# A change to a kernel

A Trainium2 kernel in raw Bass. Each change is traced through the code before it is run; then its result is given, and at the end why.

## The inputs

From the reference program:

~~~python
kernel_name = 'mk_macaron_d1_jaxref_r8_57b42b'
~~~

The reference program's inputs, by name, type and shape:

~~~text
L0_attn_x: float32 [32, 256, 128]
L0_attn_W_qk: float32 [128, 256]
L0_attn_b_qk: float32 [256]
L0_attn_W_v: float32 [128, 256]
L0_attn_b_v: float32 [256]
L0_attn_W_g: float32 [128, 256]
L0_attn_b_g: float32 [256]
L0_attn_W_o: float32 [256, 128]
L0_attn_b_o: float32 [128]
L0_ffn_Wfc_s: float32 [128, 512]
L0_ffn_bfc_s: float32 [512]
L0_ffn_Wproj_s: float32 [512, 128]
L0_ffn_bproj_s: float32 [128]
L0_ffn_Wr: float32 [128, 8]
L0_ffn_Wfc: float32 [8, 128, 512]
L0_ffn_bfc: float32 [8, 512]
L0_ffn_Wproj: float32 [8, 512, 128]
L0_ffn_bproj: float32 [8, 128]
~~~

## The kernel

This version passes the check below. Parts that the changes do not touch are left out, as marked.

~~~python
import math
from contextlib import ExitStack
import numpy as np
import concourse.bass as bass
from concourse import mybir
F32 = mybir.dt.float32
F32R = mybir.dt.float32r
U32 = mybir.dt.uint32
I32 = mybir.dt.int32
ALU = mybir.AluOpType
ACT = mybir.ActivationFunctionType
AX = mybir.AxisListType
ds = bass.ds
P = 128
SEQ = 256
TB = SEQ // P
HEADS, KD, VD = 16, 8, 16
VB = HEADS * VD
HID = 512
NE = 8
EX = NE + 1
JOB = 512
SUB = JOB // P
CH = HID // P
TOKENS = 32 * SEQ
SEQS = TOKENS // SEQ
BLOCKS = TOKENS // P
HALF = BLOCKS // 2
TILES = TOKENS // JOB
GRAIN = JOB // 2
MOST = TOKENS // 2 // GRAIN
PAIR_JOBS = NE // 2
HALF_JOBS = -(-(TOKENS // GRAIN + NE - 1) // 2)
ENTRIES = HALF_JOBS + PAIR_JOBS
JOBS = 2 * HALF_JOBS
LN_EPS = 1e-5
RMS_EPS = float(np.finfo(np.float32).eps)
DENOM_LO, DENOM_HI = 1.0, 50000.0
UP_RING, G_RING = 3, 8
PAIRS = HEADS // 2
QUADS, A_RING = HEADS // 4, 2
ROUTE, PLACE = 12, 42
HALF_TILES = TILES // 2
UP_SETS, STAGES = 3, 3
TURN_AT, SPLIT_AT = (3, 1), 4
COUNT_AT, PLACE_AT = (14, 5), (16, 7)
ROUTING_STEPS = ({12: 7, 13: 6, 15: 1, 17: 12, 18: 12, 19: 12}, {3: 5, 4: 8, 6: 1, 8: 18, 9: 18})
SHARED_FIRST = (TILES, 8)
BESIDE = (HALF_TILES, TILES - 2)
RESTORED = (14, 15, 8, 9, 10, 11, 12, 13)
LATE_SEQS, LATE_BY = 28, 4
# ... lines 52 to 58 stand in the diff
UP_ROW, UP_STRIDE = ROW + CH, ROW + 16
C_ID, C_BEFORE, C_IOTA = 0, P, 2 * P
C_LOWER = C_IOTA + NE
C_FULL = C_LOWER + NE * NE
C_EVEN = C_FULL + MOST
C_ENTRY = C_EVEN + PAIR_JOBS
C_END = C_ENTRY + 2 * ENTRIES
def job_order():
    shared = [("shared", t) for t in range(TILES)]
    pairs, whole = ([[("routed", HALF_JOBS * half + k) for k in ks] for half in range(2)]
                    for ks in (range(PAIR_JOBS), range(PAIR_JOBS, HALF_JOBS)))
    routed_order = []
    for half in range(2):
        for i, pair in enumerate(pairs[half]):
            routed_order += [pair] + whole[half][3 * i:3 * i + 3]
        routed_order += whole[half][3 * PAIR_JOBS:]
    jobs, routed_before, shared_before, sets_before = [], 0, 0, 0
    for layer in range(2):
        order = shared[:SHARED_FIRST[layer]] + routed_order + shared[SHARED_FIRST[layer]:]
        assert sorted(order) == sorted(shared + pairs[0] + whole[0] + pairs[1] + whole[1])
        for at, (kind, k) in enumerate(order):
            routed = kind == "routed"
            pair = routed and k % HALF_JOBS < PAIR_JOBS
            sets = range(sets_before, sets_before + (2 if pair else 1 if routed else 0))
            entry = ENTRIES * (k // HALF_JOBS) + (2 * (k % HALF_JOBS) if pair else k % HALF_JOBS + PAIR_JOBS)
            jobs.append({"n": len(jobs), "layer": layer, "routed": routed, "k": k, "half": k // HALF_JOBS if routed else None,
                         "first": at == 0, "last": at == len(order) - 1, "ordinal": routed_before if routed else shared_before,
                         "pair": pair, "sets": sets, "entry": entry})
            routed_before += routed
            shared_before += not routed
            sets_before += len(sets)
    return jobs
def set_users(jobs):
    return {s: (job, i) for job in jobs for i, s in enumerate(job["sets"])}
def down_schedule(jobs):
    users, slots, last = set_users(jobs), {}, -1
    for s, (job, i) in sorted(users.items()):
        free = users[s - 2][0]["n"] + 2 if s >= 2 else 0
        at = min(max(job["n"], free, last + (i > 0)), job["n"] + 1)
        assert at >= free
        slots.setdefault(at, []).append(s)
        last = at
    return slots
def ffn_programs(nc, m):
    keep, pb, sem = m["keep"], m["bank"], m["sem"]
    stats = [keep(f"stats{i}", [P, SUB, 6]) for i in range(2)]
    mv = [keep(f"mv{i}", [P, SUB, 2]) for i in range(2)]
    veps, rstd = keep("veps", [P, SUB]), [keep(f"rstd{i}", [P, SUB]) for i in range(2)]
    shifted = [keep(f"shifted{i}", [P, SUB]) for i in range(2)]
    logits = keep("logits", [P, HALF, NE])
    gap, egap1 = keep("gap", [P, BLOCKS]), keep("egap1", [P, BLOCKS])
    best = [keep(f"best{i}", [P, HALF]) for i in range(2)]
    number, total, counts = keep("number", [P, HALF]), keep("total", [P, NE]), keep("counts", [P, NE])
    parts_of, start, end = (keep(n, [P, 2, NE]) for n in ("parts_of", "start", "end"))
    first_slot, whole_slots, shift = (keep(n, [P, NE]) for n in ("first_slot", "whole_slots", "shift"))
    pairs, above = keep("pairs", [P, 2, NE, NE]), keep("above", [P, PAIR_JOBS])
    pad, over, slot_f = keep("pad", [P, 1]), keep("over", [P, ENTRIES]), keep("slot_f", [P, BLOCKS])
    expert, table = keep("expert", [P, ENTRIES]), keep("table", [P, 2 * ENTRIES], I32)
    mv_late, rstd_late = keep("mv_late", [P, BLOCKS, 2]), keep("rstd_late", [P, BLOCKS])
    veps_late, shifted_late = keep("veps_late", [P, TB]), keep("shifted_late", [P, HALF])
    stats_late = keep("stats_late", [P, TB, 6])
    logits_late, xf_late = keep("logits_late", [P, BLOCKS, NE]), keep("xf_late", [P, TB * P])
    m["region"] = -(-nc.sbuf_base // 32) * 32
    sb = m["placed"]("ffn", m["region"])
    jobs = job_order()
    of_layer = [[job for job in jobs if job["layer"] == layer] for layer in range(2)]
    routed_jobs = [job for job in jobs if job["routed"]]
    users, down_slots = set_users(jobs), down_schedule(jobs)
    x, up_shared, down_hi, down_lo, ident = m["x"], m["up_shared"], m["down_hi"], m["down_lo"], m["ident"][:]
# ... lines 128 to 136 left out
    before = const[:, C_BEFORE:C_BEFORE + P]
# ... lines 138 to 151 left out
    y_ps, t_ps, b_ps = pb(3), pb(4), pb(5)
# ... lines 153 to 180 left out
    STATS = 2 * SUB
# ... lines 182 to 198 left out
    def gathers(layer, half):
        first = BLOCKS * (2 * layer + half)
        return range(first, first + BLOCKS)
# ... lines 202 to 205 left out
    def sync_load(sp):
        sp.dma_start(x[:, 0:2 * SUB, :], m["x_dram"][:, 0:2 * SUB, :]).then_inc(loaded_x[0], 16)
        sp.dma_start(ident, m["ident_dram"]).then_inc(loaded_small, 16)
# ... lines 209 to 274 left out
    def turn_rows(pe, layer, t):
# ... lines 276 to 283 left out
        bank = t_ps if in_head and t % 2 == 0 else turn_ps
        for j in range(SUB):
            last = pe.transpose(bank[:, j * P:(j + 1) * P], xn_rows(SUB * t + j), ident)
# ... lines 287 to 334 left out
    def late_turn(pe, b):
# ... lines 336 to 339 left out
        for j in range(TB):
            last = pe.transpose(late_ps[:, j * P:(j + 1) * P], late_rows(s, j), ident)
        last.then_inc(late_turned, 1)
    def late_score(pe, b):
# ... lines 344 to 368 left out
    def tensor_jobs(pe, layer):
        def turn(job):
# ... lines 371 to 374 left out
            for j in range(SUB):
                rows = xj[job["ordinal"] % 2][:, j, :] if job["routed"] else xn_rows(SUB * job["k"] + j)
                last = pe.transpose(t_ps[:, j * P:(j + 1) * P], rows, ident)
# ... lines 378 to 414 left out
        def back(job):
            pe.wait_ge(y_taken, job["n"] + 1)
            if not job["first"]:
                earlier = jobs[job["n"] - 1]
                pe.wait_ge(rows_done if earlier["routed"] else x_updated, earlier["ordinal"] + 1)
            for j in range(SUB):
                last = pe.transpose(b_ps[:, j * P:(j + 1) * P], y_sb[:, j * P:(j + 1) * P], ident)
# ... lines 422 to 440 left out
    def take_turned(act, layer, t):
# ... lines 442 to 447 left out
        act.activation(xf[t % 2 if in_head else 1][:], t_ps if in_head and t % 2 == 0 else turn_ps, ACT.Copy).then_inc(xf_done, 1)
# ... lines 449 to 488 left out
    def scalar_jobs(act, layer):
        def take_x(job):
# ... lines 491 to 494 left out
            act.activation(x_hi[:], t_ps, ACT.Copy).then_inc(x_hi_done, 1)
# ... lines 496 to 522 left out
        def take_y(job):
# ... lines 524 to 527 left out
            if not job["first"]:
# ... lines 529 to 770 left out
    def late_vector(dve, b, p):
# ... lines 772 to 792 left out
        if (b, p) in LATE_STEPS:
            routing = late_routing.setdefault(2, choose_and_place(dve, 2))
            for _ in range(LATE_STEPS[b, p]):
# ... lines 796 to 826 left out
    def vector_jobs(dve, layer, meanwhile):
        def split_x(job):
            n = job["n"]
            dve.wait_ge(x_hi_done, n + 1)
            dve.tensor_tensor(x_lo[:], t_ps, x_hi[:].bitcast(F32), ALU.subtract).then_inc(x_lo_done, 1)
# ... lines 832 to 898 left out
        rows = slice(q % 2 * HALF, (q % 2 + 1) * HALF)
        pool.wait_ge(gap_done, q + 1)
        pool.tensor_tensor(egap[:, rows], euler[:, rows], gap[:, rows], ALU.pow).then_inc(egap_done, 1)
    def late_pool(pool, b, place):
        s = late_seq(b + 1)
        if b >= LATE_SCATTER and place:
            at = LATE_EACH * (b - LATE_SCATTER) + (place - 1) * LATE_EACH // 2
            scatter_rows(pool, 2, range(at, at + LATE_EACH // 2))
        if place == 2 and s is not None:
            pool.wait_ge(late_stats, 2 * TB * (s + 1))
            pool.tensor_tensor(veps_late[:], mv_late[:, TB * s:TB * s + TB, 1], eps[:, 0:TB], ALU.add).then_inc(late_var, 1)
            pool.wait_ge(late_var, s + 1)
            pool.tensor_tensor(rstd_late[:, TB * s:TB * s + TB], veps_late[:], half_neg[:, 0:TB], ALU.pow).then_inc(late_rstd, 1)
    def pool_gather(pool, k):
        layer, half = k // (2 * BLOCKS), k // BLOCKS % 2
        pool.wait_ge(y_stored, 16 * (JOBS * layer + HALF_JOBS * (half + 1)))
        if k >= G_RING:
            pool.wait_ge(combined, k - G_RING + 1)
        pool.indirect_dma_start(ring[:, k % G_RING, :], None, m["y_slot_rows"][half], slots_of(half, k % BLOCKS))\
            .then_inc(gathered[k % G_RING], 16)
    return {"sync_load": sync_load, "sync_jobs": sync_jobs, "sync_store": sync_store, "sync_end": sync_end,
            "tensor_route": tensor_route, "tensor_jobs": tensor_jobs, "scalar_route": scalar_route, "scalar_jobs": scalar_jobs,
            "vector_preset": vector_preset, "vector_route": vector_route, "vector_gates": vector_gates, "combine": combine,
            "vector_jobs": vector_jobs, "pool_route": pool_route, "pool_scatter": pool_scatter, "pool_gather": pool_gather,
            "gathers": gathers, "late_turn": late_turn, "late_score": late_score, "late_place": late_place, "late_cleared": late_cleared,
            "late_placed": late_placed, "late_take": late_take, "late_vector": late_vector, "late_stats_of": late_stats_of, "late_pool": late_pool,
            "vector_resume": vector_resume}
def retention_programs(nc, m, late):
    sb, pb = m["placed"]("ret", m["region"]), m["bank"]
    def sem(n):
        return m["sem"]("ret_" + n)
    seqs = SEQS
    x, ident = m["x"], m["ident"][:]
    mask = sb("mask", [P, 2 * P])
    decay = sb("decay", [P, 2, SEQ])
    wqk_hi = sb("wqk_hi", [P, 2 * P], F32R)
    wqk_lo = sb("wqk_lo", [P, 2 * P], F32R)
    wvg_hi = sb("wvg_hi", [P, 2 * VB], F32R)
    wvg_lo = sb("wvg_lo", [P, 2 * VB], F32R)
    wo = sb("wo", [P, VB // P, P])
    bvg = sb("bvg", [P, 2 * VB])
    bo = sb("bo", [P, P])
    f = sb("f", [P, 2, SEQ])
    sums = sb("sums", [P, SEQ])
    bqk = sb("bqk", [P, 2])
    pick = sb("pick", [P, 32 + QUADS - 1])
    eps = sb("eps", [P, TB])
    half_neg = sb("half_neg", [P, TB])
    power = sb("power", [P, TB * HEADS])
    v = [sb(f"v{i}", [P, TB, PAIRS, 3, VD]) for i in range(2)]
    parts = sb("parts", [P, 2, 2, SEQ], F32R)
    x_hi = [sb(f"x_hi{i}", [P, SEQ], F32R) for i in range(2)]
    x_lo = [sb(f"x_lo{i}", [P, SEQ], F32R) for i in range(2)]
    r_turned = sb("r_turned", [P, TB * VB])
    w_qk, w_vg = sums, f[:].rearrange("p k t -> p (k t)")
    xn = sb("xn", [P, TB, P])
    carrier = sb("carrier", [P, 1])
    stats = sb("stats", [P, TB, 6])
    mv = sb("mv", [P, TB, 2])
    veps = sb("veps", [P, TB])
    rstd = sb("rstd", [P, TB])
    qk = [sb(f"qk{i}", [P, QUADS, 2, SEQ], F32R) for i in range(2)]
    gates = [sb(f"gates{i}", [P, TB, VB]) for i in range(2)]
    masked = [sb(f"masked{i}", [P, 4, CAUSAL]) for i in range(QUADS)]
    absed = [sb(f"absed{i}", [P, 4, CAUSAL]) for i in range(A_RING)]
    r_sb = [sb(f"r_sb{i}", [P, TB * VB]) for i in range(2)]
    square = sb("square", [P, TB * VB])
    denom = sb("denom", [P, TB * HEADS])
    ssum = sb("ssum", [P, TB * HEADS])
# ... lines 968 to 973 stand in the diff
    stats_step, var_eps, rstd_done, xn_done = sem("stats_step"), sem("var_eps"), sem("rstd_done"), sem("xn_done")
    bias_added = sem("bias_added")
    xn_turned, x_hi_done, x_lo_done = sem("xn_turned"), sem("x_hi_done"), sem("x_lo_done")
    qk_projected, v_projected, g_projected = sem("qk_projected"), sem("v_projected"), sem("g_projected")
    f_done, hi_done, lo_done = sem("f_done"), sem("hi_done"), sem("lo_done")
    qk_spread, qk_loaded = sem("qk_spread"), sem("qk_loaded")
    v_done, g_done = sem("v_done"), sem("g_done")
    scored, mask_done, off_done, mixed = sem("scored"), sem("mask_done"), sem("off_done"), sem("mixed")
    abs_done, summed = sem("abs_done"), sem("summed")
    sums_taken, sums_turned = sem("sums_taken"), sem("sums_turned")
    r_evicted, r_back, r_taken, square_done = sem("r_evicted"), sem("r_back"), sem("r_taken"), sem("square_done")
    norm_step, root_done, r_gated, norm_applied = sem("norm_step"), sem("root_done"), sem("r_gated"), sem("norm_applied")
    gated_turned, gated_t_done, out_done, x_updated = sem("gated_turned"), sem("gated_t_done"), sem("out_done"), m["ret_updated"]
    jobs_over = 16 * JOBS
    STATS, NORM = 2 * TB, 4
    def first(b):
        return b == 0
    def after(b, n):
        return b > n
    def before_end(b, n):
        return b < seqs - n
    def sync_load(sp):
        for dst, src in ((w_qk[:], m["w_qk_dram"]), (w_vg, m["w_vg_dram"]), (bqk[:], m["b_qk_dram"]),
                         (decay[:].rearrange("p k t -> p (k t)"), m["decay_dram"]),
                         (bvg[:], m["b_vg_dram"].partition_broadcast(P)), (mask[:], m["mask_dram"]),
                         (wo[:], m["w_o_dram"]), (bo[:], m["b_o_dram"].partition_broadcast(P))):
            sp.dma_start(dst, src).then_inc(loaded, 16)
    def sync(sp):
        def spread(b, par):
            sp.wait_ge(lo_done, b + 1)
            if not first(b):
                sp.wait_ge(qk_loaded, 16 * b)
            for copy in range(4):
                src = parts[:].bitcast(F32).rearrange("p k h t -> p (k h) t")
                of_q, of_k = copy // 2, 2 + copy % 2
                sp.dma_start(m["qk_copies"][:, copy], src[:, of_q:of_k + 1:of_k - of_q, :]).then_inc(qk_spread, 16)
            sp.wait_ge(qk_spread, 64 * (b + 1))
            if after(b, 1):
                sp.wait_ge(scored, PAIRS * (b - 1))
            sp.dma_start(qk[par][:].bitcast(F32).rearrange("p g k t -> p g (k t)"), m["qk_rows"]).then_inc(qk_loaded, 16)
        for b in range(seqs):
            spread(b, b % 2)
    def tensor(pe):
        def turn(b):
            pe.wait_ge(xn_done, TB * (b + 1))
            if isinstance(b, int) and b == 1:
                pe.wait_ge(g_done, 1)
            elif not first(b):
                pe.wait_ge(g_done, b - 1)
            for j in range(TB):
                last = pe.transpose(p_ps[:, 0, j * P:(j + 1) * P], xn[:, j, :], ident)
            last.then_inc(xn_turned, 1)
        def project_qk(b, par):
            pe.wait_ge(x_lo_done, b + 1)
            for k in range(2):
                cols = slice(k * P, (k + 1) * P)
                pe.matmul(p_ps[:, k, :], wqk_hi[:, cols], x_hi[par][:], start=True, stop=False)
                pe.matmul(p_ps[:, k, :], wqk_hi[:, cols], x_lo[par][:], start=False, stop=False)
                last = pe.matmul(p_ps[:, k, :], wqk_lo[:, cols], x_hi[par][:], start=False, stop=True)
            last.then_inc(qk_projected, 1)
        def project_rows(par, cols, done):
            for j in range(TB):
                hi, lo = (part[par][:, j * P:(j + 1) * P] for part in (x_hi, x_lo))
                pe.matmul(p_ps[:, j, :], hi, wvg_hi[:, cols], start=True, stop=False)
                pe.matmul(p_ps[:, j, :], hi, wvg_lo[:, cols], start=False, stop=False)
                last = pe.matmul(p_ps[:, j, :], lo, wvg_hi[:, cols], start=False, stop=True)
            last.then_inc(done, 1)
        def project_v(b, par):
            if first(b):
                pe.wait_ge(f_done, 1)
            elif before_end(b, 1):
                pe.wait_ge(f_done, b + 2)
            else:
                pe.wait_ge(g_done, b)
            project_rows(par, slice(0, VB), v_projected)
        def project_g(b, par):
            pe.wait_ge(v_done, b + 1)
            project_rows(par, slice(VB, 2 * VB), g_projected)
        def scores(b, par, p):
            if p == 0:
                pe.wait_ge(qk_loaded, 16 * (b + 1))
            if not first(b) or p >= 2:
                pe.wait_ge(off_done, PAIRS * b + p - 1)
            for block_of_k in (1, 0):
                for i in range(2):
                    g, j = (2 * p + i) // 4, (2 * p + i) % 4
                    rows = slice(32 * j, 32 * j + 32)
                    q, k = qk[par][rows, g, 0, block_of_k * P:SEQ], qk[par][rows, g, 1, block_of_k * P:(block_of_k + 1) * P]
                    out = s_ps[:, p % 2, i, P:SEQ] if block_of_k else s_ps[:, p % 2, i, SEQ:2 * SEQ]
                    last = pe.matmul(out, k, q, start=True, stop=True)
            last.then_inc(scored, 1)
        def mix(b, par, half, i):
            if i == 0:
                pe.wait_ge(off_done, PAIRS * b + 4 * half + 4)
                if half == 0:
                    pe.wait_ge(v_done, b + 1)
                    if not first(b):
                        pe.wait_ge(r_evicted, b)
                    late["late_cleared"](pe, b)
            base = half * SEQ
            for j in range(TB):
                for quarter in range(4):
                    p = 4 * half + quarter
                    rows = slice(32 * quarter, 32 * quarter + 32)
                    values = v[par][:, j, p, i:i + 2, :].rearrange("p a d -> p (a d)")
                    scores_of = masked[p // 2][:, 2 * (p % 2) + i, :]
                    src = scores_of[:, 0:P] if j else scores_of[:, P:3 * P]
                    last = pe.matmul(r_ps[rows, base + j * P:base + SEQ], values, src,
                                     start=(i == 0 and j == 0), stop=(i == 1 and j == 1))
            if i == 1:
                last.then_inc(mixed, 1)
        def add_up(b, r):
            pe.wait_ge(abs_done, QUADS * b + r + 1)
            if r == 0 and not first(b):
                pe.wait_ge(sums_taken, b)
            one = pick[:, QUADS - 1 - r:QUADS - 1 - r + 32]
            for j in range(TB):
                for quarter in range(4):
                    rows = slice(32 * quarter, 32 * quarter + 32)
                    cols = slice(0, P) if j else slice(P, CAUSAL)
                    last = pe.matmul(a_ps[rows, j * P:SEQ], one, absed[r % A_RING][:, quarter, cols],
                                     start=(r == 0 and j == 0), stop=(r == QUADS - 1 and j == 1))
            last.then_inc(summed, 1)
        def turn_r(b):
            pe.wait_ge(r_evicted, b + 1)
            if after(b, 1):
                pe.wait_ge(x_updated, b - 1)
            for j in range(TB):
                for k in range(VB // P):
                    last = pe.transpose(t_ps[:, j * VB + k * P:j * VB + (k + 1) * P],
                                        r_turned[:, k * SEQ + j * P:k * SEQ + (j + 1) * P], ident)
# ... lines 1105 to 1118 stand in the diff
                for k in range(VB // P):
                    last = pe.transpose(t_ps[:, k * SEQ + j * P:k * SEQ + (j + 1) * P],
                                        r_sb[par][:, j * VB + k * P:j * VB + (k + 1) * P], ident)
            last.then_inc(gated_turned, 1)
        def project_out(b):
            pe.wait_ge(gated_t_done, b + 1)
            late["late_placed"](pe, b + 3)
            for j in range(TB):
                for k in range(VB // P):
                    last = pe.matmul(t_ps[:, j * P:(j + 1) * P], gated_t[:, k * SEQ + j * P:k * SEQ + (j + 1) * P],
                                     wo[:, k, :], start=(k == 0), stop=(k == VB // P - 1))
            last.then_inc(out_done, 1)
        def sequence(b, par):
            for p in range(PAIRS):
                if p < PAIRS - 1:
# ... lines 1134 to 1155 stand in the diff
                        pe.wait_ge(r_evicted, b)
# ... lines 1157 to 1179 stand in the diff
        turn(0)
        project_qk(0, 0)
        project_v(0, 0)
        project_g(0, 0)
        turn(1)
        project_qk(1, 1)
        scores(0, 0, 0)
# ... lines 1187 to 1196 stand in the diff
        turn_gated(seqs - 2, 0)
        project_out(seqs - 2)
        turn_gated(seqs - 1, 1)
        project_out(seqs - 1)
    def scalar_prepare(act):
        act.wait_ge(loaded, 128)
        act.activation(wqk_hi[:], w_qk[:], ACT.Copy).then_inc(split_hi, 1)
        act.activation(wvg_hi[:], w_vg, ACT.Copy).then_inc(split_hi, 1)
    def scalar(act):
        def take_x(b, par):
            act.wait_ge(xn_turned, b + 1)
            act.activation(x_hi[par][:], p_ps[:, 0, :], ACT.Copy).then_inc(x_hi_done, 1)
        def round_qk(b):
            act.wait_ge(f_done, b + 1)
            if not first(b):
                act.wait_ge(qk_spread, 64 * b)
            act.activation(parts[:, :, 0, :], f[:], ACT.Copy).then_inc(hi_done, 1)
        def take_off(b, p):
            act.wait_ge(mask_done, PAIRS * b + p + 1)
            heads = slice(2 * (p % 2), 2 * (p % 2) + 2)
            act.activation(masked[p // 2][:, heads, 2 * P:3 * P], s_ps[:, p % 2, :, 3 * P:4 * P], ACT.Copy).then_inc(off_done, 1)
        def magnitudes(b, q):
            act.wait_ge(off_done, PAIRS * b + 2 * q + 2)
            if not first(b) or q >= A_RING:
                act.wait_ge(summed, QUADS * b + q - A_RING + 1)
            act.activation(absed[q % A_RING][:], masked[q][:], ACT.Abs).then_inc(abs_done, 1)
        def evict_r(b):
            act.wait_ge(mixed, 2 * (b + 1))
            if not first(b):
                act.wait_ge(r_back, b)
            act.activation(r_turned[:], r_ps, ACT.Copy).then_inc(r_evicted, 1)
        def take_r(b, par):
            act.wait_ge(r_back, b + 1)
            if after(b, 1):
                act.wait_ge(gated_turned, b - 1)
            act.activation(r_sb[par][:], t_ps, ACT.Copy).then_inc(r_taken, 1)
            if after(b, 1):
                act.wait_ge(out_done, b - 1)
            act.activation(square[:], t_ps, ACT.Square).then_inc(square_done, 1)
        def take_sums(b):
            act.wait_ge(summed, QUADS * (b + 1))
            if not first(b):
                act.wait_ge(sums_turned, b)
            act.activation(sums[:], a_ps[:, 0:SEQ], ACT.Copy).then_inc(sums_taken, 1)
        def take_gated(b):
            act.wait_ge(gated_turned, b + 1)
            if before_end(b, 1):
                act.wait_ge(norm_step, NORM * (b + 1) + 3)
            act.activation(gated_t[:], t_ps, ACT.Copy).then_inc(gated_t_done, 1)
# ... lines 1246 to 1260 stand in the diff
                    if not first(b):
                        take_sums(b - 1)
                    magnitudes(b, 1)
                if p == 4:
# ... lines 1265 to 1274 stand in the diff
            round_qk(b)
# ... lines 1276 to 1284 stand in the diff
    def vector_prepare(dve):
        dve.memset(half_neg[:], -0.5)
        dve.memset(power[:], -0.5)
        dve.memset(eps[:], LN_EPS).then_inc(preset, 1)
        for i in range(2):
            dve.memset(v[i][:, :, :, 1, :], 0.0)
        dve.memset(pick[:], 0.0).then_inc(preset, 1)
        dve.wait_ge(preset, 2)
        dve.memset(pick[:, QUADS - 1:QUADS], 1.0).then_inc(preset, 1)
        for k, (lo, src, hi) in enumerate(((wqk_lo, w_qk[:], wqk_hi), (wvg_lo, w_vg, wvg_hi))):
            dve.wait_ge(split_hi, k + 1)
            dve.tensor_tensor(lo[:], src, hi[:].bitcast(F32), ALU.subtract).then_inc(split_lo, 1)
    def vector(dve, meanwhile):
        def prep_stats(b):
            if not first(b):
                dve.wait_ge(rstd_done, b)
                dve.wait_ge(xn_done, TB * b)
            for j in range(TB):
                dve.bn_stats(stats[:, j, :], x[:, ds(TB * b + j, 1), :].squeeze(1)).then_inc(stats_step, 1)
            dve.wait_ge(stats_step, STATS * b + TB)
            dve.memset(carrier[:], 0.0)
            for j in range(TB):
                dve.bn_aggr(mv[:, j, :], stats[:, j, :]).then_inc(stats_step, 1)
        def prep_normalise(b):
            dve.wait_ge(rstd_done, b + 1)
            dve.wait_ge(stats_step, STATS * (b + 1))
            if not first(b):
                dve.wait_ge(xn_turned, b)
            for j in range(TB):
                dve.tensor_scalar(xn[:, j, :], x[:, ds(TB * b + j, 1), :].squeeze(1), mv[:, j, 0:1],
                                  rstd[:, j:j + 1], ALU.subtract, ALU.mult).then_inc(xn_done, 1)
        def split_x(b, par):
            dve.wait_ge(x_hi_done, b + 1)
            dve.tensor_tensor(x_lo[par][:], p_ps[:, 0, :], x_hi[par][:].bitcast(F32), ALU.subtract).then_inc(x_lo_done, 1)
        def fold_decay(b):
            dve.wait_ge(qk_projected, b + 1)
            if not first(b):
                dve.wait_ge(lo_done, b)
            for k in range(2):
                last = dve.scalar_tensor_tensor(f[:, k, :], p_ps[:, k, :], bqk[:, k:k + 1], decay[:, k, :], ALU.add, ALU.mult)
            last.then_inc(f_done, 1)
        def split_qk(b):
            dve.wait_ge(hi_done, b + 1)
            dve.tensor_tensor(parts[:, :, 1, :], f[:], parts[:, :, 0, :].bitcast(F32), ALU.subtract).then_inc(lo_done, 1)
        def take_v(b, par):
            dve.wait_ge(v_projected, b + 1)
            if after(b, 1):
                dve.wait_ge(mixed, 2 * (b - 1))
            pairs = "p (q i d) -> p q i d"
            for j in range(TB):
                last = dve.tensor_tensor(v[par][:, j, :, 0:3:2, :], p_ps[:, j, :].rearrange(pairs, q=PAIRS, i=2),
                                         bvg[:, 0:VB].rearrange(pairs, q=PAIRS, i=2), ALU.add)
            last.then_inc(v_done, 1)
        def take_g(b, par):
            dve.wait_ge(g_projected, b + 1)
            if after(b, 1):
                dve.wait_ge(r_gated, b - 1)
            dve.tensor_tensor(gates[par][:], p_ps, bvg[:, VB:2 * VB].unsqueeze(1).to_broadcast([P, TB, VB]), ALU.add)\
               .then_inc(g_done, 1)
        def apply_mask(b, p):
            dve.wait_ge(scored, PAIRS * b + p + 1)
            if not first(b):
                dve.wait_ge(mixed, 2 * (b - 1) + p // 4 + 1)
                dve.wait_ge(abs_done, QUADS * (b - 1) + p // 2 + 1)
            heads = slice(2 * (p % 2), 2 * (p % 2) + 2)
            dve.tensor_tensor(masked[p // 2][:, heads, 0:2 * P], s_ps[:, p % 2, :, P:3 * P],
                              mask[:].unsqueeze(1).to_broadcast([P, 2, 2 * P]), ALU.mult).then_inc(mask_done, 1)
        def norm_denominator(b):
            base = NORM * b
# ... lines 1354 to 1360 stand in the diff
            dve.scalar_tensor_tensor(denom[:], denom[:], RMS_EPS, denom[:], ALU.mult, ALU.mult).then_inc(norm_step, 1)
        def norm_power(b):
            base = NORM * b
            dve.wait_ge(norm_step, base + 2)
            dve.wait_ge(square_done, b + 1)
            if not first(b):
                dve.wait_ge(norm_applied, b)
            dve.tensor_reduce(ssum[:], square[:].rearrange("p (h d) -> p h d", d=VD), AX.X, ALU.add).then_inc(norm_step, 1)
            dve.wait_ge(norm_step, base + 3)
            dve.scalar_tensor_tensor(ssum[:], ssum[:], 1.0 / VD, denom[:], ALU.mult, ALU.add).then_inc(norm_step, 1)
        def norm_apply(b, par):
            wide = r_sb[par][:].rearrange("p (h d) -> p h d", d=VD)
            dve.wait_ge(r_gated, b + 1)
            dve.wait_ge(root_done, b + 1)
            dve.tensor_tensor(wide, wide, ssum[:].unsqueeze(2).to_broadcast([P, TB * HEADS, VD]), ALU.mult)\
               .then_inc(norm_applied, 1)
        def update(b):
            dve.wait_ge(out_done, b + 1)
            dve.wait_ge(bias_added, b + 1)
            rows = x[:, ds(TB * b, TB), :].rearrange("p j c -> p (j c)")
            dve.tensor_tensor(rows, t_ps[:, 0:SEQ], rows, ALU.add).then_inc(x_updated, 1)
        def sequence(b, par):
            for p in range(PAIRS):
                apply_mask(b, p)
                meanwhile(b, p)
                if p == 0:
                    if not first(b):
                        take_g(b, par)
                    if before_end(b, 2):
                        prep_normalise(b + 2)
                if p == 2 and before_end(b, 2):
                    split_x(b + 2, par)
                if p == 3:
                    if after(b, 2):
                        update(b - 3)
                    if before_end(b, 3):
                        prep_stats(b + 3)
                if p == 4 and before_end(b, 2):
                    fold_decay(b + 2)
                if p == 5:
                    if after(b, 1):
                        norm_apply(b - 2, par)
                    if before_end(b, 2):
                        split_qk(b + 2)
                if p == 6 and before_end(b, 1):
                    take_v(b + 1, 1 - par)
                if p == 7 and not first(b):
                    norm_denominator(b - 1)
                    norm_power(b - 1)
        dve.wait_ge(m["y_stored"], jobs_over)
        prep_stats(0)
        prep_normalise(0)
        split_x(0, 0)
        fold_decay(0)
        split_qk(0)
        take_v(0, 0)
        take_g(0, 0)
        prep_stats(1)
        prep_normalise(1)
        split_x(1, 1)
        fold_decay(1)
        split_qk(1)
        prep_stats(2)
        for b in range(seqs):
            sequence(b, b % 2)
        update(seqs - 3)
        norm_apply(seqs - 2, 0)
        norm_denominator(seqs - 1)
        norm_power(seqs - 1)
        update(seqs - 2)
        late["late_stats_of"](dve, seqs - 2)
        norm_apply(seqs - 1, 1)
        update(seqs - 1)
    def gpsimd(pool, meanwhile):
        def prep_rstd(b):
            pool.wait_ge(stats_step, STATS * (b + 1))
            if not first(b):
                pool.wait_ge(xn_done, TB * b)
            pool.tensor_tensor(veps[:], mv[:, :, 1], eps[:], ALU.add).then_inc(var_eps, 1)
            pool.wait_ge(var_eps, b + 1)
            pool.tensor_tensor(rstd[:], veps[:], half_neg[:], ALU.pow).then_inc(rstd_done, 1)
        def add_bias(b):
            pool.wait_ge(xn_done, TB * (b + 1))
            rows = x[:, ds(TB * b, TB), :]
            pool.tensor_tensor(rows, rows, bo[:].unsqueeze(1).to_broadcast([P, TB, P]), ALU.add).then_inc(bias_added, 1)
        def apply_gates(b, par):
            pool.wait_ge(r_taken, b + 1)
            pool.wait_ge(g_done, b + 1)
            flat = r_sb[par][:].rearrange("p (j c) -> p j c", j=TB)
            pool.tensor_tensor(flat, flat, gates[par][:], ALU.mult).then_inc(r_gated, 1)
        def root(b):
            pool.wait_ge(norm_step, NORM * (b + 1))
            pool.tensor_tensor(ssum[:], ssum[:], power[:], ALU.pow).then_inc(root_done, 1)
        def sequence(b, par):
            if after(b, 1):
                root(b - 2)
            meanwhile(b, 0)
            if before_end(b, 2):
                add_bias(b + 2)
            if before_end(b, 3):
                prep_rstd(b + 3)
            meanwhile(b, 1)
            if not first(b):
                apply_gates(b - 1, 1 - par)
            meanwhile(b, 2)
        pool.wait_ge(preset, 3)
        pool.wait_ge(m["y_stored"], jobs_over)
        prep_rstd(0)
        pool.wait_ge(loaded, 128)
        add_bias(0)
        prep_rstd(1)
        add_bias(1)
        prep_rstd(2)
        for b in range(seqs):
            sequence(b, b % 2)
        root(seqs - 2)
        apply_gates(seqs - 1, 1)
        root(seqs - 1)
    return {"sync_load": sync_load, "sync": sync, "tensor": tensor, "scalar_prepare": scalar_prepare, "scalar": scalar,
            "vector_prepare": vector_prepare, "vector": vector, "gpsimd": gpsimd, "x_updated": x_updated}
def build(nc, x, const, mask, decay, w_qk, b_qk, w_vg, b_vg, w_o, b_o, wfc_s, wproj_s, wr, wfc, wproj, biases,
          x_slots, y_slots, up_rows, qk_copies, out):
    ctx = ExitStack()
    with ctx:
# ... lines 1485 to 1488 left out
        psum = ctx.enter_context(nc.psum_tensor("psum", [P, 8, 512], F32))
        def bank(k, count=1):
# ... lines 1491 to 1499 left out
        m = {
# ... lines 1501 to 1507 left out
            "ident": sb("ident", [P, P]), "wr": sb("wr", [P, NE]), "biases": sb("biases", [P, EX, CH + 1]),
# ... lines 1509 to 1603 left out
def decay_factors():
    gamma = (1.0 - 2.0 ** (-5.0 - np.arange(HEADS)))[:, None]
    at = np.arange(SEQ)[None, :]
    scale = np.sqrt((1.0 - gamma ** (at + 1)) / (1.0 - gamma))
    both = np.stack([gamma ** (at - P) / scale, gamma ** (P - at)], axis=1)
    return np.repeat(both, KD, axis=0).reshape(P, 2 * SEQ).astype(np.float32)
# ... lines 1610 to 1623 left out
def kernel(L0_attn_x, L0_attn_W_qk, L0_attn_b_qk, L0_attn_W_v, L0_attn_b_v, L0_attn_W_g, L0_attn_b_g,
# ... lines 1625 to 1658 left out
    args.append(nc.dram_tensor("qk_copies", (4 * P, 2 * SEQ), F32).ap())
# ... lines 1660 to 1663 left out
~~~

## The check

Each version is built for the chip and then run in the instruction-level simulator with its race detector on. The run must end, and the outputs must be finite and agree with the reference within bounds. A version can fail by a data race, a semaphore race, a deadlock, NaN or inf, wrong values, a read of memory that it has not written, or a refusal by the build. The simulator fills memory that was never written with NaN and refuses most reads of bytes that still belong to an earlier tile.

## Change 1, to the kernel above

~~~diff
--- before.py
+++ after.py
@@ -52,7 +52,7 @@
 LATE_COUNT, LATE_PLACE, LATE_SCATTER = 21, 22, 24
 LATE_EACH = 4
 LATE_FIRST = LATE_EACH * (SEQS - LATE_SCATTER)
-LATE_STEPS = {**{(20, p): 2 for p in range(6)}, (20, 6): 1, (21, 6): 1, (22, 2): 1, (22, 6): 2, (22, 7): 4, (23, 0): 4, (23, 1): 4,
+LATE_STEPS = {**{(20, p): 2 for p in range(6)}, (20, 6): 1, (21, 6): 1, (22, 3): 1, (22, 6): 2, (22, 7): 4, (23, 0): 4, (23, 1): 4,
               (23, 2): 4, (23, 3): 3, (23, 4): 3, (23, 5): 2, (23, 6): 2, (23, 7): 3}
 CAUSAL = 3 * P
 ROW = 2 * HID
@@ -968,6 +968,7 @@
     gated_t = square
     s_ps = pb(0, 4).rearrange("p (r i c) -> p r i c", r=2, i=2)
     r_ps, a_ps, t_ps = pb(4), pb(5), pb(6)
+    s_t_ps = a_ps[:, SEQ:2 * SEQ]
     p_ps = pb(7).rearrange("p (k t) -> p k t", k=2)
     loaded = sem("loaded")
     split_hi, split_lo, preset = sem("split_hi"), sem("split_lo"), sem("preset")
@@ -1105,14 +1106,15 @@
             last.then_inc(r_back, 1)
         def turn_sums(b):
             pe.wait_ge(sums_taken, b + 1)
-            pe.wait_ge(square_done, b + 1)
+            if not first(b):
+                pe.wait_ge(norm_step, NORM * (b - 1) + 1)
             for j in range(TB):
-                last = pe.transpose(t_ps[:, j * P:(j + 1) * P], sums[:, j * P:(j + 1) * P], ident)
+                last = pe.transpose(s_t_ps[:, j * P:(j + 1) * P], sums[:, j * P:(j + 1) * P], ident)
             last.then_inc(sums_turned, 1)
         def turn_gated(b, par):
             pe.wait_ge(norm_applied, b + 1)
             if before_end(b, 1):
-                pe.wait_ge(norm_step, NORM * (b + 1) + 1)
+                pe.wait_ge(square_done, b + 2)
             else:
                 pe.wait_ge(x_updated, b)
             for j in range(TB):
@@ -1134,22 +1136,21 @@
                     scores(b, par, p + 1)
                 elif before_end(b, 1):
                     scores(b + 1, 1 - par, 0)
-                if p == 0:
-                    if not first(b):
-                        add_up(b - 1, 2)
+                if p == 0 and not first(b):
+                    add_up(b - 1, 2)
+                    mix(b - 1, 1 - par, 1, 0)
+                if p == 1:
                     if after(b, 2):
                         turn_gated(b - 3, 1 - par)
-                if p == 1:
                     if before_end(b, 2):
                         turn(b + 2)
+                if p == 2:
                     if not first(b):
-                        mix(b - 1, 1 - par, 1, 0)
+                        mix(b - 1, 1 - par, 1, 1)
+                        add_up(b - 1, 3)
                     if b == LATE_PLACE:
                         pe.wait_ge(gated_t_done, b - 2)
                         late["late_place"](pe, b)
-                if p == 2 and not first(b):
-                    mix(b - 1, 1 - par, 1, 1)
-                    add_up(b - 1, 3)
                 if p == 3:
                     if after(b, 2):
                         project_out(b - 3)
@@ -1157,23 +1158,22 @@
                         late["late_turn"](pe, b)
                     if before_end(b, 2):
                         project_qk(b + 2, par)
+                    if not first(b):
+                        turn_sums(b - 1)
                 if p == 4:
                     add_up(b, 0)
+                    add_up(b, 1)
+                if p == 5:
+                    late["late_score"](pe, b)
                     if not first(b):
                         turn_r(b - 1)
-                if p == 5:
-                    late["late_score"](pe, b)
                     if before_end(b, 1):
                         project_v(b + 1, 1 - par)
-                    add_up(b, 1)
                 if p == 6:
                     mix(b, par, 0, 0)
-                    if not first(b):
-                        turn_sums(b - 1)
-                if p == 7:
                     mix(b, par, 0, 1)
-                    if before_end(b, 1):
-                        project_g(b + 1, 1 - par)
+                if p == 7 and before_end(b, 1):
+                    project_g(b + 1, 1 - par)
         pe.wait_ge(preset, 3)
         pe.wait_ge(m["y_stored"], jobs_over)
         pe.wait_ge(split_lo, 2)
@@ -1187,10 +1187,10 @@
         for b in range(seqs):
             sequence(b, b % 2)
         add_up(seqs - 1, 2)
-        turn_gated(seqs - 3, 1)
         mix(seqs - 1, 1, 1, 0)
         mix(seqs - 1, 1, 1, 1)
         add_up(seqs - 1, 3)
+        turn_gated(seqs - 3, 1)
         project_out(seqs - 3)
         turn_r(seqs - 1)
         turn_sums(seqs - 1)
@@ -1246,15 +1246,14 @@
         def sequence(b, par):
             for p in range(PAIRS):
                 take_off(b, p)
-                if p == 0:
-                    if not first(b):
-                        magnitudes(b - 1, 3)
+                if p == 0 and not first(b):
+                    magnitudes(b - 1, 3)
+                if p == 1:
+                    magnitudes(b, 0)
                     if after(b, 2):
                         take_gated(b - 3)
-                if p == 1:
                     if before_end(b, 2):
                         take_x(b + 2, par)
-                    magnitudes(b, 0)
                 if p == 2 and not first(b):
                     evict_r(b - 1)
                 if p == 3:
@@ -1265,10 +1264,10 @@
                     late["late_take"](act, b)
                     if before_end(b, 2):
                         round_qk(b + 2)
+                if p == 5:
+                    magnitudes(b, 2)
                     if not first(b):
                         take_r(b - 1, 1 - par)
-                if p == 5:
-                    magnitudes(b, 2)
         act.wait_ge(m["y_stored"], jobs_over)
         for b in range(2):
             take_x(b, b)
@@ -1276,9 +1275,9 @@
         for b in range(seqs):
             sequence(b, b % 2)
         magnitudes(seqs - 1, 3)
-        take_gated(seqs - 3)
         evict_r(seqs - 1)
         take_sums(seqs - 1)
+        take_gated(seqs - 3)
         take_r(seqs - 1, 1)
         take_gated(seqs - 2)
         take_gated(seqs - 1)
@@ -1354,7 +1353,7 @@
             dve.wait_ge(sums_turned, b + 1)
             if not first(b):
                 dve.wait_ge(norm_step, base)
-            taken = t_ps[:, 0:SEQ].rearrange("p (j i k) -> p j i k", j=TB, k=32)[:, :, :, 0:QUADS]
+            taken = s_t_ps.rearrange("p (j i k) -> p j i k", j=TB, k=32)[:, :, :, 0:QUADS]
             dve.tensor_scalar(denom[:].rearrange("p (j k i) -> p j i k", j=TB, i=4), taken, DENOM_LO, DENOM_HI,
                               ALU.max, ALU.min).then_inc(norm_step, 1)
             dve.wait_ge(norm_step, base + 1)
~~~

### Trace

1. The hunks in order.
 - `LATE_STEPS`: the one DVE routing step at (22, 2) moves to (22, 3).
 - `s_t_ps = a_ps[:, SEQ:2 * SEQ]`: a new view, bank 5, columns 256:512.
 - `turn_sums` writes `s_t_ps` instead of bank 6, and waits `norm_step` instead of `square_done`. `turn_gated` waits `square_done, b + 2` instead of `norm_step`.
 - PE `sequence`: `turn_gated`, the half-1 `mix`, `turn_sums`, `turn_r`, `add_up(b, 1)` and `late_place` change places.
 - PE tail: `turn_gated(29)` goes behind `add_up(31, 3)`.
 - ACT `sequence`: `take_gated` moves to p 1 and `take_r` to p 5. ACT tail: `take_gated(29)` follows `take_sums(31)`.
 - DVE: `norm_denominator` reads `s_t_ps`.

2. Late step. At b = 22, PE p 2 issues scores(22, 3), then mix and add_up, then waits `gated_t_done, 20` and calls `late_place`. The DVE step now stands after apply_mask(22, 3), whose `scored` comes from scores(22, 3), issued before `late_place`. Is there a cycle with project_out(19) at p 3, which has a `late_placed` wait? DVE runs `meanwhile(22, 3)` before `update(19)`, so that step does not stand behind `out_done`. The bodies of `late_place` and `late_placed` are left out. The printed order shows no cycle.

3. Bank 6 (`t_ps`). Take b = 10. PE p 1: turn_gated(7) waits `norm_applied, 8` and `square_done, 9`, the latter from take_r(8) in ACT sequence 9 at p 5. So both ACT reads of turned r(8) are over. take_gated(7) waits `norm_step, 4*8+3 = 35`, so the reduce that reads `square` for sequence 8 is over before `gated_t`, the same bytes, is written. project_out(7) at p 3 waits `gated_t_done, 8`; update(7) waits `out_done, 8`; turn_r(9) at p 5 waits `x_updated, 8`. Every handover in bank 6 has a wait, and turn_sums no longer uses that bank.

4. Do the moved waits deadlock? PE p 2 issues mix(9, half 1, i = 1) and add_up(9, 3). ACT evict_r(9) at p 2 waits `mixed, 20`, take_sums(9) at p 3 waits `summed, 40`, and turn_sums(9) at PE p 3 waits `sums_taken, 10` and `norm_step, 33`, which DVE reached in sequence 9. add_up(10, 1) at p 4 waits `abs_done, 42`, from magnitudes(10, 1) at ACT p 3, which needs `summed, 40`. magnitudes(10, 2) needs `summed, 41`, from add_up(10, 0). magnitudes(10, 0) at p 1 needs `summed, 39`, from add_up(9, 2) at PE p 0. apply_mask(10, 4) needs `mixed, 20`, from PE p 2, and scores(10, 4) stands later at p 3. No cycle.

5. First trips. At b = 0, turn_sums is not reached. At b = 1, turn_sums(0) skips the `norm_step` wait because nothing has read `s_t_ps`. DVE norm_denominator(0) waits `sums_turned, 1`, so the bytes are written before they are read. The view gives [P, 2, 4, 32], cut to 4 columns, the shape that was used before.

6. Accumulation bits in bank 5. The Trainium skill's PSUM page says a first matmul clears bits over the whole bank for the quadrants written. Does turn_sums disturb an open group? turn_sums(9) stands after add_up(9, 3), which ends the group, and before add_up(10, 0), which starts the next with `start=True`. The sums were copied out by then (`sums_taken, 10`). Clearing bits leaves the data in columns 256:512 alone. Values survive.

7. Engine collisions in bank 5. The same page forbids two engines in one bank and quadrant together, even at disjoint columns, and calls for a guard by bank and quadrant. The DVE read of `s_t_ps` covers all 128 partitions. PE writes columns 0:256 in all four quadrants through `add_up`. Pairings with norm_denominator(9), at DVE sequence 10 p 7, are taken in turn.
 - add_up(10, 0) and add_up(10, 1), PE p 4: they precede scores(10, 7) at p 6. apply_mask(10, 7) waits `scored, 88`, and matmuls complete in program order. Ordered before the read.
 - turn_sums(9): ordered by `sums_turned, 10`. turn_sums(10): ordered by `norm_step, 37`, the increment of that very read.
 - take_sums(10), ACT sequence 11 p 3: it follows take_off(11, 3), which waits `mask_done, 92`. That apply_mask is behind the read on DVE, and norm_denominator(9) is followed by a wait on its own `norm_step`. Ordered.
 - add_up(10, 3), PE sequence 11 p 2: scores(11, 3) ahead of it waits `off_done, 90`, hence apply_mask(11, 1), behind the read. Ordered.
 - add_up(10, 2), PE sequence 11 p 0: followed in step 8.

8. What stands in front of add_up(10, 2)? scores(11, 0) at sequence 10 p 7 waits `off_done, 87` and `qk_loaded, 192`; project_g(11) waits `v_done, 12`, from DVE p 6; scores(11, 1) waits `off_done, 88`; add_up(10, 2) waits `abs_done, 43`. The strongest for DVE is `off_done, 88`, which proves `mask_done, 88`, the increment of apply_mask(10, 7). DVE then runs `meanwhile(10, 7)`, waits `sums_turned, 10`, and only after that reads bank 5. Nothing PE has passed proves that read finished.

9. Does another chain supply it? `abs_done, 43` comes from magnitudes(10, 2) at ACT p 5, before that read. `qk_loaded, 192` rests on split_qk(11) at DVE sequence 9 p 5. `r == 0` gates the `sums_taken` wait, so r = 2 has none. `norm_step` is awaited on PE only in turn_sums(10), sequence 11 p 3, after the write. In the other direction, DVE waits on nothing that add_up(10, 2) increments before the read. The pair is unordered both ways, from norm_denominator(0) against add_up(1, 2) onward.

10. Could timing hide it? The read is short and starts soon after apply_mask, while PE needs take_off and one set of scores first. At (22, 7) four routing steps stand on DVE between apply_mask and the read, which moves it toward the PE write. That is timing, not order. In the old form the read was in bank 6 and `turn_gated` waited on its `norm_step`; the new bank received no matching guard before r = 2.

11. Tail. norm_denominator(30) in DVE sequence 31 p 7 faces add_up(31, 2), issued after the loop behind `abs_done, 127` alone, then mix with `off_done, 256`, then add_up(31, 3) behind `abs_done, 128`. None proves the read. turn_sums(31) waits `norm_step, 121` and is safe. take_gated(29) waits `norm_step, 123`, and its PE transpose follows add_up(31, 3); no cycle appears.

12. Weighing. Bank 6, the deadlock checks, the first writes and the accumulation bits hold on the printed lines. One fault remains: DVE reads bank 5, columns 256:512, while PE may write bank 5, columns 0:256, in `add_up(b, 2)`, in the same quadrants. The bytes are disjoint, so the outcome depends on the check treating a bank as the unit, and it names PSUM bank conflicts as races. The forecast is a data race by bank conflict, with some room for a pass.

Verdict before the run: it fails with a data race (chance of passing: 27 in 100).

### Result

The version failed with a data race.

~~~text
PsumBankConflict: PSUM bank conflict (core 0): PE WRITE(psum) and the earlier DVE READ(psum) both use PSUM bank 5, partitions 0-31, and nothing orders them: the earlier instruction is DVE instruction #738 and engine PE is only synchronized with DVE instructions through #737.
Prior Instruction I-21932 : DVE TensorScalarPtr wait:S[ret_sums_turned]>=1 out=[dt.float32@ret_denom_118_set:[[32, 128], [16, 2], [1, 4], [4, 4]]] in=[dt.float32@psum_set+2816:[[4096, 128], [32, 8], [1, 4]], 1, 50000] op0=AluOpType.max reverse0=False op1=AluOpType.min reverse1=False apply_transpose=False is_tensor_scalar_addr=False is_scalar_tensor_tensor=False is_tensor_tensor_scan=False negate_second_output=False  update:S[ret_norm_step]++1
Current Instruction I-5507 :  PE Matmult wait:S[ret_abs_done]>=7 out=[dt.float32@psum_set+2560:[[4096, 32], [1, 256]]] in=[dt.float32@ret_absed0_113_set+128:[[1536, 128], [1, 256]], dt.float32@ret_pick_87_set+1:[[35, 128], [1, 32]]] start_tensor_calc=False stop_tensor_calc=False tile_size=(128, 32) tile_position=(0, 0) 
~~~

## Trying a fix

Steps 7 to 9 found this fault. The DVE read waiting `sums_turned` 1 is norm_denominator(0), at 2816 in bank 5; the PE write waiting `abs_done` 7 is add_up(1, 2), at 2560. A repair can put `norm_step` 4 * (b - 1) + 1 before add_up(b, 2); placed inside `add_up`, it also covers the tail.

~~~diff
--- before.py
+++ after.py
@@ -1088,4 +1088,6 @@
             if r == 0 and not first(b):
                 pe.wait_ge(sums_taken, b)
+            if r == 2 and not first(b):
+                pe.wait_ge(norm_step, NORM * (b - 1) + 1)
             one = pick[:, QUADS - 1 - r:QUADS - 1 - r + 32]
             for j in range(TB):
~~~

The awaited increment belongs to the bank 5 read itself, so add_up(b, 2) and what PE issues later follow it. The new risk is a deadlock, but that read needs only turn_sums(b - 1) and scores(b, 7), both issued earlier on PE; before the change `turn_gated` awaited the same count in that slot. What remains is a fault hidden later, likely in the left-out late routing around b = 22. A pass is expected. Chance of passing: 85 in 100.

The patched version passed the check.

The patched version passed, though not run on a chip. The run confirms that the new `norm_step` wait closes the conflict without a deadlock. It cures the fault. PE gives up starting `add_up(b, 2)` during the read, and the wait kept in `turn_sums` becomes redundant. The wait could also stand before both calls.

"needs only turn_sums(b - 1) and scores(b, 7)" is false: `take_v`, ahead on DVE at p 6, also waits `v_projected`, from `project_v` at PE p 5, which is issued ahead of add_up(b, 2) as well. That `turn_gated` awaited the same count in that slot holds from b = 2 on; at the reported b = 1 no `turn_gated` stood there.

## Why change 1 failed

The rule that decides is the one in the message and on the Trainium skill's PSUM page: one bank and quadrant, whatever the columns. By that page, accesses overlapping in time on a chip raise `PSUM_COLLISION` and can corrupt the read. How often they would overlap here is not run.

Before the change the sums were read from bank 6, away from `add_up`, and from norm_denominator(1) on `turn_gated` held the next PE write there until the read was done.

The trace in hindsight. Steps 7 to 9 decided it: they cleared the other pairs that they list in bank 5 and left one, and the first pair that step 9 names is exactly the reported one. Their recounted values hold.

The result settles step 12's doubt whether disjoint bytes in one bank count, and step 10's whether timing hides the pair from the check. Step 1 leaves out that `mix(b, par, 0, 1)` moves from p 7 to p 6. Step 2 rested partly on the left-out `late_place` and `late_placed`; the pass of the patched version agrees with its finding of no cycle. The failing run stopped at the first conflict, so the tail pairs of step 11, add_up(31, 2) and add_up(31, 3) against norm_denominator(30), were not seen to fail. Step 11 misses a third access, and step 12 counts only `add_up(b, 2)`: in the ACT tail take_sums(31) also reads bank 5, and none of its waits proves that DVE read, because no `take_off` of a later sequence stands before it. In the patched version add_up(31, 2) waits `norm_step, 121`; add_up(31, 3) follows it on PE and take_sums(31) waits `summed, 128`, so the one wait covers all three.

To carry over. When a PSUM result moves into unused columns of a bank that another engine still writes, check that every access of another engine to that bank and quadrant, read or write and at any columns, is ordered before or after the write and the read of that result. A wait on an increment issued just before the read on the reader's own engine does not prove the read.
